# A change to a kernel

A Trainium2 kernel in raw Bass. Each change is traced through the code before it is run; then its result is given, and at the end why.

## The inputs

From the reference program:

~~~python
kernel_name = 'mk_macaron_d2_jaxref_r8_26ffb4'
~~~

The reference program's inputs, by name, type and shape:

~~~text
L0_attn_hidden_states: float32 [16, 256, 128]
L0_attn_attention_mask: int32 [4, 512]
L0_attn_Wq: float32 [128, 128]
L0_attn_bq: float32 [128]
L0_attn_Wqa: float32 [128, 128]
L0_attn_bqa: float32 [128]
L0_attn_Wk: float32 [128, 128]
L0_attn_bk: float32 [128]
L0_attn_Wka: float32 [128, 128]
L0_attn_bka: float32 [128]
L0_attn_Wv: float32 [128, 128]
L0_attn_bv: float32 [128]
L0_attn_gamma: float32 [128]
L0_attn_beta: float32 [128]
L0_ffn_gate_w: float32 [16, 128]
L0_ffn_w_gate_up: float32 [16, 128, 128]
L0_ffn_w_down: float32 [16, 64, 128]
L0_ffn_shared_w_gate: float32 [352, 128]
L0_ffn_shared_w_up: float32 [352, 128]
L0_ffn_shared_w_down: float32 [128, 352]
L0_ffn_shared_gate_w: float32 [1, 128]
L1_attn_Wq: float32 [128, 128]
L1_attn_bq: float32 [128]
L1_attn_Wk: float32 [128, 128]
L1_attn_bk: float32 [128]
L1_ffn_Wr1: float32 [64, 128]
L1_ffn_br1: float32 [64]
L1_ffn_Wr2: float32 [8, 64]
L1_ffn_br2: float32 [8]
L1_ffn_W1: float32 [8, 512, 128]
L1_ffn_b1: float32 [8, 512]
L1_ffn_W2: float32 [8, 128, 512]
L1_ffn_b2: float32 [8, 128]
~~~

## The kernel

This version passes the check below. Parts that the changes do not touch are left out, as marked.

~~~python
import math
from contextlib import ExitStack
import concourse.bass as bass
from concourse import mybir
ALU = mybir.AluOpType
ACT = mybir.ActivationFunctionType
F32 = mybir.dt.float32
F32R = mybir.dt.float32r
U32 = mybir.dt.uint32
AX_X = mybir.AxisListType.X
P = 128
D = 128
TILES = 4
GTOK = TILES * P
SEQ = 256
GROUPS = 8
E0, F0 = 16, 64
PAIRS = E0 // 2
# ... lines 19 to 21 left out
E1, H1 = 8, 512
CH1 = H1 // P
N1 = E1 * CH1
RING = 4
ALL = GROUPS * TILES
SLOTS = GTOK
TOKENS = GROUPS * GTOK
# ... lines 29 to 40 stand in the diff
BIG = 1.0e30
INV = float(D) ** -0.5
# ... lines 43 to 45 left out
W0_COLS = C_SD + len(SH_ROWS) * D
W0_PARTS = 4
# ... lines 48 to 58 stand in the diff
SMALL_COLS = 0
# ... lines 60 to 68 stand in the diff
    with ExitStack() as ctx:
        def sb(name, shape, dt=F32):
            return ctx.enter_context(nc.sbuf_tensor(name, shape, dt))
# ... lines 72 to 78 stand in the diff
                pass
            return high, sb(name + "_low", [P, cols], F32R), raw
        with nc.sbuf_tensor("staged", [P, STAGES, REC], F32R) as staged:
            pass
        w0h, w0l, w0raw = split_weights("w0", W0_COLS)
        with nc.sbuf_tensor("experts_raw", [P, E1, REC], F32) as experts_raw:
            pass
        experts = sb("experts", [P, E1, REC], F32R)
        work = sb("work", [P, 2, RING, GTOK])
        with nc.sbuf_tensor("attn", [P, 2, RING, GTOK], F32) as attn:
# ... lines 89 to 91 left out
        with nc.sbuf_tensor("ysb", [P, 2, BLOCKS, D], F32) as ysb:
            pass
        with nc.sbuf_tensor("sel_raw", [64, PAIRS + 2, P], F32) as sel_raw:
            pass
        sel = sb("sel", [64, PAIRS + 2, P], F32R)
        xn = sb("xn", [P, 2, TILES, D])
        xT = sb("xT", [P, 2, GTOK])
        xh, xl = sb("xh", [P, 2, GTOK], F32R), sb("xl", [P, 2, GTOK], F32R)
# ... lines 100 to 106 stand in the diff
        yT = sb("yT", [P, GTOK])
        hr = sb("hr", [65, GTOK])
        st = sb("st", [P, 2, TILES, 6])
        mv = sb("mv", [P, 2, TILES, 2])
# ... lines 111 to 117 stand in the diff
        hold = sb("hold", [P, 2])
        rt = sb("rt", [P, 8, TILES * (E0 + 1)])
        mx = sb("mx", [P, 8, TILES])
# ... lines 121 to 151 stand in the diff
        YB = [bank[3], bank[4]]
        Y0, CB, TB, RB = bank[4], bank[5], bank[6], bank[6]
# ... lines 154 to 162 stand in the diff
        s_raw1, s_raw2 = sem("s_w1_loaded"), sem("s_w2_loaded")
        s_w12h, s_w12l = sem("s_w12_high"), sem("s_w12_low")
        s_wh, s_wl = sem("s_weights_high"), sem("s_weights_low")
        s_mhalf, s_sel, s_hr1 = sem("s_minus_half"), sem("s_selectors"), sem("s_hr_ones")
        s_bhi, s_blo = sem("s_bias_rows_high"), sem("s_bias_rows_low")
        s_out = sem("s_out")
        s_ve, s_rstd, s_xn = sem("s_var_eps"), sem("s_rstd"), sem("s_xn")
        s_T, s_xh, s_xl = sem("s_xn_transposed"), sem("s_xT_high"), sem("s_xT_low")
        s_ct = sem("s_comb_transposed_copied")
        s_yT, s_xo = sem("s_yT"), sem("s_x_updated_by_ffn")
        s_oT = sem("s_out_transposed")
# ... lines 174 to 189 stand in the diff
        m_up, m_he, m_hiA, m_hiD, m_lo, m_Y = (sem("m_" + n) for n in ("up", "gelu_f", "high_act", "high_dve", "low", "down"))
        m_ye, m_yT, m_yo = (sem("m_" + n) for n in ("y_biased", "y_transposed", "y_rows"))
        m_yb = [sem(f"m_y_loaded{p}") for p in (0, 1)]
        A0N = ("ln", "ln_of_1", "one", "two", "ve1", "rstd1", "ve2", "rstd2", "xn", "T", "hT", "q", "k", "qt", "v", "qT", "kT", "l1",
               "d1", "vc", "e1", "wq", "pool", "mixed", "l2", "mixt", "d2", "e2", "w2", "pk")
        a0 = {n: sem("a0_" + n) for n in A0N}
        A1N = ("ln", "ln_of_1", "one", "two", "ve1", "rstd1", "xn", "xnc", "T", "xT", "q", "k", "qT", "kT", "s", "nmax", "e", "a",
               "aT", "aTc", "o")
        a1 = {n: sem("a1_" + n) for n in A1N}
        block = ctx.enter_context(nc.Block())
        def tile_of(g, j):
            return X[:, bass.ds(g * TILES + j, 1), :]
        def group_of(g):
# ... lines 203 to 208 stand in the diff
            if k < PAIRS:
                return w[:, C_D + k * D:C_D + (k + 1) * D]
# ... lines 211 to 219 left out
        def rows(k):
            return P if k < PAIRS else SH_ROWS[k - PAIRS]
        class Chain:
            def __init__(self, eng, s, base, n=0):
                self.eng, self.s, self.base, self.n = eng, s, base, n
            def mark(self, ins):
                self.n += 1
                ins.then_inc(self.s, 1)
            def need(self):
                self.eng.wait_ge(self.s, self.base + self.n)
        def ffn_groups(eng, f, kind, occ, back, finish, then=None, to=None):
# ... lines 231 to 255 left out
        def _(sp):
            sp.dma_start(X[:, 0:TILES, :], x_dram[:, 0:TILES, :]).then_inc(s_x0, 16)
            sp.dma_start(small[:, 0:FIRST_SMALL], small_in[:, 0:FIRST_SMALL]).then_inc(s_small, 16)
            for n in range(W0_PARTS):
                part = slice(n * W0_PART, (n + 1) * W0_PART)
                sp.dma_start(w0raw[:, part], w0_in[:, part]).then_inc(s_raw[n], 16)
# ... lines 262 to 289 stand in the diff
                sp.dma_start(staged[:, t % STAGES, :].bitcast(F32), experts[:, bass.ds(e, 1), :].bitcast(F32))\
                    .then_inc(m_w[t % STAGES], 16)
            def load_y(u, g):
                q = GROUPS * u + g
                if g == 0:
                    for p in (0, 1):
                        done = (MOE_TILES * (u + 1) + 1 - p) // 2
# ... lines 297 to 311 stand in the diff
                    load_y(u, g)
                    if u and g >= 2:
# ... lines 314 to 316 left out
            sp.wait_ge(s_out, 16 * GROUPS)
        @block.gpsimd
        def _(pool):
# ... lines 320 to 323 left out
            def power(s_in, s_done, n, p):
                pool.wait_ge(s_in, n + 1)
                nc.gpsimd.tensor_tensor(rstd[:, p, :], ve[:, p, :], mhalf[:], ALU.pow).then_inc(s_done, 1)
# ... lines 327 to 350 left out
            def step0(n, p, second, norm):
                if norm and second:
                    power(a0["ve2"], a0["rstd2"], n + 1, 1 - p)
                for k in (0, 1):
                    pool.wait_ge(s_w12h, n * 2 + k + 1)
                    high, low = slice(2 * k * H1, (2 * k + 1) * H1), slice((2 * k + 1) * H1, (2 * k + 2) * H1)
                    one = bass.ds(n, 1)
                    nc.gpsimd.tensor_tensor(experts[:, one, low], experts_raw[:, one, low], experts[:, one, high].bitcast(F32),
                                            ALU.subtract).then_inc(s_w12l, 1)
                if norm:
                    if isinstance(n, int) and n == GROUPS - 2:
                        power(s_ve, s_rstd, GROUPS, 0)
                    else:
                        power(a0["ve1"], a0["rstd1"], n + 2, p)
            def step1(n, p, second, norm):
                if norm and second:
# ... lines 367 to 411 stand in the diff
            ffn_groups(pool, 1, 0, 1, ffn0, none)
# ... lines 413 to 418 left out
        def _(act):
            A = nc.scalar.activation
            def w0_high(n):
                part = slice(n * W0_PART, (n + 1) * W0_PART)
                act.wait_ge(s_raw[n], 16)
                A(w0h[:, part], w0raw[:, part], ACT.Copy).then_inc(s_wh, 1)
            def take_xT(m, p):
                act.wait_ge(s_T, m + 1)
                A(xT[:, p, :], TB[:], ACT.Copy)
                A(xh[:, p, :], TB[:], ACT.Copy).then_inc(s_xh, 1)
# ... lines 429 to 474 left out
            def route_rows(u):
                for g in range(GROUPS):
                    q, p = GROUPS * u + g, g % 2
                    act.wait_ge(m_T, q + 1)
                    A(xT[:, p, :], TB[:], ACT.Copy).then_inc(m_xT, 1)
                    act.wait_ge(m_hid, q + 1)
                    if q:
# ... lines 482 to 488 stand in the diff
                    t = MOE_TILES * u + i
                    act.wait_ge(m_gT, t + 1)
                    A(xh[:, t % 2, :], TB[:], ACT.Copy).then_inc(m_xh, 1)
# ... lines 492 to 517 left out
            def attn0():
# ... lines 519 to 525 left out
                def step(n, p, second, norm):
# ... lines 527 to 532 left out
                    for k in (0, 1):
                        high, low = slice(2 * k * H1, (2 * k + 1) * H1), slice((2 * k + 1) * H1, (2 * k + 2) * H1)
# ... lines 535 to 551 left out
            def attn1():
# ... lines 553 to 556 left out
                def step(n, p, second, norm):
# ... lines 558 to 560 left out
                    A(attn[:, 0, p, :], bank[p][:], ACT.Identity, bias=cst("bq1")).then_inc(a1["qT"], 1)
# ... lines 562 to 565 left out
                    act.wait_ge(a1["xn"], n + 1)
                    if not (isinstance(n, int) and n < 2):
                        act.wait_ge(a1["o"], n - 1)
                    A(t4(comb_bc[:, p, :]), xn[:, p], ACT.Copy).then_inc(a1["xnc"], 1)
# ... lines 570 to 576 left out
                        ahead1(n + 1, 1 - p)
# ... lines 578 to 585 stand in the diff
            ffn_groups(act, 1, 0, 1, back0, finish0)
# ... lines 587 to 590 left out
        def _(pe):
# ... lines 592 to 596 left out
            def transpose4(dst, src, n=P):
                for j in range(TILES):
                    last = nc.tensor.transpose(dst[0:n, j * P:(j + 1) * P], src(j), ident)
                return last
# ... lines 601 to 689 left out
            def start_a0(n, p):
                pe.wait_ge(a0["hT"], n + 1)
                MM(bank[p][:], cst("wq"), xT[:, p, :], start=True, stop=True).then_inc(a0["q"], 1)
            def keys(n, p):
                MM(bank[2 + p][:], cst("wk"), xT[:, p, :], start=True, stop=True).then_inc(a0["k"], 1)
            def start_a1(n, p):
                pe.wait_ge(a1["xT"], n + 1)
                MM(bank[2 + p][:], cst("wk1"), xT[:, p, :], start=True, stop=True).then_inc(a1["k"], 1)
                if not (isinstance(n, int) and n < 2):
                    pe.wait_ge(a1["two"], n - 1)
                MM(bank[p][:], cst("wq1"), xT[:, p, :], start=True, stop=True).then_inc(a1["q"], 1)
# ... lines 701 to 707 stand in the diff
                    pe.wait_ge(a0["hT"], 1)
                out_T(s_yT, r + 1)
            def route_rows(u):
                def front(g):
                    q, p = GROUPS * u + g, g % 2
# ... lines 713 to 719 stand in the diff
                    pe.wait_ge(m_xT, q + 1)
                    if q:
                        pe.wait_ge(m_ge, q)
                    MM(bank[7][0:64, :], cst("wr1"), xT[:, p, :], start=True, stop=True).then_inc(m_hid, 1)
# ... lines 724 to 733 left out
                    if q:
                        pe.wait_ge(m_pos, q)
# ... lines 736 to 745 left out
            def moe(u):
                pe.wait_ge(s_ones, 1)
# ... lines 748 to 757 stand in the diff
                    n = t * CH1 + c
# ... lines 759 to 798 left out
            def tok_major(dst, src, w, bias=None):
                if bias is not None:
                    row = brow[:, bias, :].unsqueeze(1).broadcast_to([64, TILES, D])
# ... lines 802 to 806 left out
            def attn0():
                tri0, tri1 = cst("tri0"), cst("tri1")
# ... lines 809 to 867 left out
            def attn1():
                def weights_T(n, p):
                    pe.wait_ge(a1["a"], n + 1)
                    for j in range(TILES):
                        for h in (0, 1):
                            at = (j % 2) * SEQ + h * P
# ... lines 874 to 914 left out
            pe.wait_ge(s_hr1, 1)
# ... lines 916 to 922 left out
        def _(dve):
            V = nc.vector
# ... lines 925 to 930 stand in the diff
                V.tensor_tensor(w0l[:, part], w0raw[:, part], w0h[:, part].bitcast(F32), ALU.subtract).then_inc(s_wl, 1)
# ... lines 932 to 934 left out
            def variance(ch, src, p):
# ... lines 936 to 943 left out
                ch.mark(last)
                yield
# ... lines 946 to 954 stand in the diff
                yield from variance(ch, lambda j: tile_of(g, j), p)
                plus_eps(p).then_inc(s_ve, 1)
            def norm_of(m, g, p):
                dve.wait_ge(s_rstd, m + 1)
                normed(lambda j: tile_of(g, j), p).then_inc(s_xn, 1)
            def split(m, p):
                dve.wait_ge(s_xh, m + 1)
                V.tensor_tensor(xl[:, p, :], TB[:], xh[:, p, :].bitcast(F32), ALU.subtract).then_inc(s_xl, 1)
            def tab(i, w):
                return rt[:, i, 0:TILES * w].rearrange("p (j e) -> p j e", j=TILES)
            def route_max(ch, s, r, E, w):
# ... lines 966 to 972 left out
                ins = V.tensor_tensor(tab(0, E), lg[:, :, 0:E], over(rmx[:, 0, :], E), ALU.subtract)
# ... lines 974 to 1046 left out
            def all_of(steps):
                for _ in steps:
                    pass
# ... lines 1050 to 1093 left out
                normed(lambda j: tile_of(n, j), p).then_inc(a1["xn"], 1)
# ... lines 1095 to 1140 left out
            def in_turns(*all_steps):
                left = list(all_steps)
# ... lines 1143 to 1214 left out
            def attn1():
# ... lines 1216 to 1241 left out
                def update(n, p):
                    dve.wait_ge(s["o"], n + 1)
                    V.tensor_tensor(group_of(n), group_of(n), t4(bank[p][:]), ALU.add).then_inc(s["two"], 1)
# ... lines 1245 to 1258 left out
            mch = Chain(dve, m_chain, 0)
            def then(ins):
# ... lines 1261 to 1266 stand in the diff
                        last = V.bn_stats(st[:, p, j, :], tile_of(g, j))
                    then(last)
                    for j in range(TILES):
                        last = V.bn_aggr(mv[:, p, j, :], st[:, p, j, :])
                    then(last)
# ... lines 1272 to 1282 stand in the diff
                    for j in range(TILES):
                        last = V.max(top[:, g * TILES + j, :], bank[5][:, j * 32:j * 32 + E1])
                    then(last)
# ... lines 1286 to 1291 stand in the diff
                                         top_f[:].unsqueeze(2).broadcast_to([P, 2 * TILES, E1]), ALU.is_equal))
                    ins = V.tensor_tensor(mask[:, p], chosen[:, :, 0, :], chosen[:, :, 1, :], ALU.add)
# ... lines 1294 to 1296 left out
                    V.tensor_tensor(so_far[:, g + 1, :], so_far[:, g, :], in_group[:], ALU.add).then_inc(m_sofar, 1)
                    dve.wait_ge(m_sofar, q + 1)
                def place(g):
                    q = GROUPS * u + g
                    dve.wait_ge(m_rank, q + 1)
# ... lines 1302 to 1342 stand in the diff
                tile_list(u)
                shares(u)
                def low_x(i):
                    t = MOE_TILES * u + i
                    dve.wait_ge(m_xh, t + 1)
                    V.tensor_tensor(xl[:, t % 2, :], TB[:], xh[:, t % 2, :].bitcast(F32), ALU.subtract).then_inc(m_xl, 1)
                def rows_out(i):
                    t = MOE_TILES * u + i
                    dve.wait_ge(m_yT, t + 1)
# ... lines 1352 to 1359 stand in the diff
                    t = MOE_TILES * u + i
                    n = t * CH1 + c
# ... lines 1362 to 1364 left out
                        dve.wait_ge(m_hiA, t * NA + HI_BY_ACT.index(c) + 1)
                    else:
# ... lines 1367 to 1396 stand in the diff
            ffn_groups(dve, 1, 0, 1, back0, finish)
# ... lines 1398 to 1401 left out
def kernel(**inputs):
# ... lines 1403 to 1425 left out
    wr2 = np.concatenate([a["L1_ffn_Wr2"].T, a["L1_ffn_br2"][None, :]], axis=0)
    parts = {
# ... lines 1428 to 1441 left out
        "iota": np.broadcast_to(np.tile(np.arange(E1), 2 * TILES), (P, 2 * TILES * E1)),
        "region": np.broadcast_to(np.tile(np.arange(E1) * TOKENS, TILES), (P, TILES * E1)),
# ... lines 1444 to 1449 stand in the diff
    shared_down = np.zeros((len(SH_ROWS) * P, D), np.float32)
    shared_down[:SHARED] = a["L0_ffn_shared_w_down"].T
# ... lines 1452 to 1456 left out
    ], axis=1)
    w1 = a["L1_ffn_W1"].transpose(2, 0, 1).reshape(D, -1)
    w2 = a["L1_ffn_W2"].transpose(0, 2, 1).reshape(E1 * CH1, P, D).transpose(1, 0, 2).reshape(P, -1)
# ... lines 1460 to 1471 stand in the diff
    args.append(nc.dram_tensor("out", arrays["x"].shape, F32, kind="ExternalOutput").ap())
    program(nc, *args)
    r = run(nc, [arrays], core_ids=[0])
    return r.results[0]["out"]
~~~

## The check

Each version is built for the chip and then run in the instruction-level simulator with its race detector on. The run must end, and the outputs must be finite and agree with the reference within bounds. A version can fail by a data race, a semaphore race, a deadlock, NaN or inf, wrong values, a read of memory that it has not written, or a refusal by the build. The simulator fills memory that was never written with NaN and refuses most reads of bytes that still belong to an earlier tile. The race detector takes semaphore waits and drains, with what follows from them, as order. Queue order serves between TensorE's matmuls and transposes, except in the row-tile case below; on another engine it does not order a compute instruction's write after an earlier compute instruction's read, whatever the distance. It also counts as data races, when nothing orders them, two engines on one PSUM bank and 32-partition quadrant, reads included; two matmuls from different row tiles of one tiling mode into one bank and quadrant; and two Pool instructions in which different Q7 cores both read or both write the same 16 partitions, the cores being counted from each operand's start partition. A wait on an engine's compute instruction covers its earlier compute instructions. Most reads of SBUF or PSUM bytes last written under another tensor's name are refused, padding included.

## Change 1, to the kernel above

~~~diff
--- before.py
+++ after.py
@@ -29,12 +29,13 @@
 MOE_TILES = (2 * TOKENS + E1 * (SLOTS - 1)) // SLOTS
 BLOCKS = SLOTS // P
 STAGES = 4
-IDX_RING = 8
-XG_RING = 4
+XG_RING = 3
+ROW_RING = 3
+ROW = D + 4
 REC = 4 * H1 + 8
 B1_AT, B2_AT = 4 * H1, 4 * H1 + CH1
-TAB_ROWS = (E1 + 1) * TOKENS
-Y_ROWS = 2 * TOKENS + TAB_ROWS
+SLOT_ROWS = (E1 + 1) * TOKENS
+Y_ROWS = 2 * TOKENS + 2 * SLOTS
 LO = 32
 HI_BY_ACT = (1, 3)
 EPS = 1e-5
@@ -48,11 +49,10 @@
 W0_PART = W0_COLS // W0_PARTS
 SMALL = [
     ("ident", P), ("gate0", E0 + 1), ("tie", TILES * E0),
-    ("wr1", 64), ("wr2", E1), ("br1", 1), ("gamma", 1), ("beta", 1),
-    ("bq", 1), ("bk", 1), ("wq", D), ("wqa", D), ("wk", D), ("wka", D), ("wv", D), ("bqa_row", D),
-    ("bka_row", D), ("bv_row", D), ("wq1", D), ("wk1", D), ("bq1", 1), ("bk1", 1), ("tri0", SEQ),
-    ("tri1", P), ("before", P), ("iota", 2 * TILES * E1), ("region", TILES * E1), ("upto", E1 * E1),
-    ("first_of", MOE_TILES * E1), ("quarter_of", MOE_TILES),
+    ("wr1", 64), ("wr2", E1), ("br1", 1), ("wq1", D), ("wk1", D), ("bq1", 1), ("bk1", 1), ("before", P), ("iota", 2 * TILES * E1), ("region", TILES * E1), ("upto", E1 * E1),
+    ("first_of", MOE_TILES * E1), ("quarter_of", MOE_TILES), ("slot", BLOCKS), ("spare", MOE_TILES * BLOCKS),
+    ("gamma", 1), ("beta", 1), ("bq", 1), ("bk", 1), ("wq", D), ("wqa", D), ("wk", D), ("wka", D), ("wv", D),
+    ("bqa_row", D), ("bka_row", D), ("bv_row", D), ("tri0", SEQ), ("tri1", P),
 ]
 FIRST_SMALL = P + E0 + 1 + TILES * E0
 SMALL_AT = {}
@@ -60,9 +60,9 @@
 for _n, _w in SMALL:
     SMALL_AT[_n] = (SMALL_COLS, _w)
     SMALL_COLS += _w
-def program(nc, x_in, small_in, sel_in, w0_in, w1_in, w2_in, bias_in, ids_in, empty_in, out):
-    tables = [nc.dram_tensor(f"slots{u}", (TAB_ROWS // BLOCKS, 2 * BLOCKS), U32) for u in (0, 1)]
-    normed_rows = nc.dram_tensor("normed_rows", (TOKENS, D), F32)
+ATTN0_AT = SMALL_AT["gamma"][0]
+def program(nc, x_in, small_in, sel_in, w0_in, w1_in, w2_in, bias_in, ids_in, out):
+    slot_rows = nc.dram_tensor("slot_rows", (SLOT_ROWS // BLOCKS, BLOCKS * ROW), F32)
     y_rows = nc.dram_tensor("y_rows", (Y_ROWS, D), F32)
     x_dram = x_in.rearrange("a (b p) d -> p (a b) d", p=P)
     out_dram = out.rearrange("a (b p) d -> p (a b) d", p=P)
@@ -72,7 +72,38 @@
         def sem(name):
             return ctx.enter_context(nc.semaphore(name))
         X = sb("x_sb", [P, GROUPS * TILES, D])
-        small = sb("small_sb", [P, SMALL_COLS])
+        small = sb("small_sb", [P, ATTN0_AT])
+        with ExitStack() as over_attn0:
+            def rsb(name, shape, dt=F32):
+                return over_attn0.enter_context(nc.sbuf_tensor(name, shape, dt))
+            to_row = rsb("to_row", [P, 4, BLOCKS], U32)
+            to_f = rsb("to_f", [P, 2, BLOCKS])
+            dn = rsb("dn", [P, 2, E1])
+            left = rsb("left", [P, 2, MOE_TILES])
+            live = rsb("live", [P, 3, MOE_TILES, BLOCKS])
+            pos = rsb("pos", [P, ROW_RING, TILES, 2], U32)
+            top = rsb("top", [P, ALL, E1])
+            top_at = rsb("top_at", [P, TILES, E1], U32)
+            top_f = rsb("top_f", [P, 2 * TILES])
+            chosen = rsb("chosen", [P, TILES, 2, E1])
+            mask = rsb("mask", [P, 2, TILES, E1])
+            rank = rsb("rank", [P, TILES, E1])
+            at = rsb("at", [P, TILES, 2, E1])
+            pos_f = rsb("pos_f", [P, TILES, 2])
+            in_group = rsb("in_group", [P, E1])
+            below = rsb("below", [P, ALL, E1])
+            esum = rsb("esum", [P, 2, ALL])
+            share = rsb("share", [P, 2, ALL])
+            n_int = rsb("n_int", [P, 2, E1], U32)
+            upto_t = rsb("upto_t", [P, E1, E1])
+            cum = rsb("cum", [P, 2, E1])
+            past = rsb("past", [P, MOE_TILES, E1])
+            skip = rsb("skip", [P, MOE_TILES, E1])
+            tile_f = rsb("tile_f", [P, 3, MOE_TILES])
+            tile_u = rsb("tile_u", [P, 2, MOE_TILES], U32)
+        small0 = sb("attn0_sb", [P, SMALL_COLS - ATTN0_AT])
+        brow = sb("brow", [64, 3, D], F32R)
+        spill = sb("spill", [P, 96])
         def split_weights(name, cols):
             high = sb(name + "_high", [P, cols], F32R)
             with nc.sbuf_tensor(name + "_raw", [P, cols], F32) as raw:
@@ -100,7 +131,7 @@
         with nc.sbuf_tensor("ysT", [P, 2, SLOTS], F32) as ysT:
             pass
         combT = sb("combT", [64, 2, GTOK], F32R)
-        with nc.sbuf_tensor("xg", [P, XG_RING, BLOCKS, D], F32) as xg:
+        with nc.sbuf_tensor("xg", [P, XG_RING, BLOCKS, ROW], F32) as xg:
             pass
         comb_bc = sb("comb_bc", [P, 2, GTOK])
         term = sb("term", [P, 2, GTOK])
@@ -111,7 +142,6 @@
         ve = sb("ve", [P, 2, TILES])
         rstd = sb("rstd", [P, 2, TILES])
         mhalf = sb("mhalf", [P, TILES])
-        brow = sb("brow", [64, 3, D], F32R)
         euler = sb("euler", [P, TILES * E1])
         gates = sb("gates", [P, 3, 2 * TILES])
         cm = sb("cm", [P, TILES, P], F32R)
@@ -121,31 +151,11 @@
         rmx = sb("rmx", [P, 8, TILES])
         rsum = sb("rsum", [P, 2, TILES])
         rinv = sb("rinv", [P, 2, TILES])
-        ids = sb("ids", [P, ALL, 2, 2], U32)
-        idx = sb("idx", [P, IDX_RING, 2 * BLOCKS], U32)
-        pos = sb("pos", [P, ALL, 2], U32)
+        ids = sb("ids", [P, ALL], U32)
+        row = sb("row", [P, ROW_RING, TILES, ROW])
+        n_next = sb("n_next", [P, E1 + 1])
         ones = sb("ones", [P, P])
-        top = sb("top", [P, ALL, E1])
-        top_at = sb("top_at", [P, TILES, E1], U32)
-        top_f = sb("top_f", [P, 2 * TILES])
-        chosen = sb("chosen", [P, TILES, 2, E1])
-        mask = sb("mask", [P, 2, TILES, E1])
-        rank = sb("rank", [P, TILES, E1])
-        at = sb("at", [P, TILES, 2, E1])
-        pos_f = sb("pos_f", [P, TILES, 2])
-        in_group = sb("in_group", [P, E1])
         so_far = sb("so_far", [P, GROUPS + 1, E1])
-        below = sb("below", [P, ALL, E1])
-        expd = sb("expd", [P, ALL, E1])
-        esum = sb("esum", [P, 2, ALL])
-        share = sb("share", [P, 2, ALL])
-        n_int = sb("n_int", [P, 2, E1], U32)
-        upto_t = sb("upto_t", [P, E1, E1])
-        cum = sb("cum", [P, 2, E1])
-        past = sb("past", [P, MOE_TILES, E1])
-        skip = sb("skip", [P, MOE_TILES, E1])
-        tile_f = sb("tile_f", [P, 2, MOE_TILES])
-        tile_u = sb("tile_u", [P, 2, MOE_TILES], U32)
         bank = [ctx.enter_context(nc.psum_tensor(f"bank{i}", [P, GTOK], F32)) for i in range(8)]
         GATE, UP = bank[0:2], bank[2:4]
         RINGB = [bank[0], bank[1], bank[2], bank[7]]
@@ -154,9 +164,11 @@
         CB2 = [bank[5], bank[7]]
         def cst(name, rows=P):
             a, w = SMALL_AT[name]
+            if a >= ATTN0_AT:
+                return small0[0:rows, a - ATTN0_AT:a - ATTN0_AT + w]
             return small[0:rows, a:a + w]
         ident = cst("ident")
-        B_ROWS = SMALL_AT["bqa_row"][0]
+        B_ROWS = SMALL_AT["bqa_row"][0] - ATTN0_AT
         s_small, s_small2, s_sel_raw = sem("s_first_small_loaded"), sem("s_small_loaded"), sem("s_sel_loaded")
         s_x0, s_x1 = sem("s_first_x_loaded"), sem("s_x_loaded")
         s_raw = [sem(f"s_w0_raw{n}_loaded") for n in range(W0_PARTS)]
@@ -174,16 +186,15 @@
         r0 = {n: sem("s0_" + n) for n in ("chain", "logits", "d", "exp", "comb", "combT")}
         s_up, s_silu, s_t, s_u, s_uh, s_ul, s_dn = (sem("s0_" + n) for n in ("up", "silu", "gated", "scaled", "high", "low", "down"))
         s_gate, s_cb = sem("s0_gate"), sem("s0_comb_bc")
+        s_row0, s_zero = sem("s_row_ring_zero"), sem("s_slot_rows_zero")
         s_ids, s_tail, s_ones = sem("s_ids_loaded"), sem("s_expert_biases_loaded"), sem("s_ones")
-        s_empty = sem("s_tables_empty")
         m_chain, m_x = sem("m_chain"), sem("m_x_updated")
         m_ve, m_rstd, m_xn, m_T, m_xT = (sem("m_" + n) for n in ("var_eps", "rstd", "xn", "transposed", "xT"))
         m_hid, m_ge, m_lg, m_mask, m_rank, m_pos = (sem("m_" + n) for n in ("hidden", "gelu_r", "logits", "mask", "rank", "pos"))
-        m_st = [sem(f"m_xn_stored{p}") for p in (0, 1)]
-        m_tab = [sem(f"m_table{u}_written") for u in (0, 1)]
+        m_rows = [sem(f"m_rows_sent{b}") for b in range(ROW_RING)]
+        m_ids, m_live, m_to = sem("m_row_ids"), sem("m_live_slots"), sem("m_result_rows")
         m_sofar, m_cnt, m_tile, m_below, m_exp = (sem("m_" + n) for n in ("so_far", "counts", "tile_list", "below", "exp"))
         m_w = [sem(f"m_staged{b}") for b in range(STAGES)]
-        m_ix = [sem(f"m_idx{b}") for b in range(IDX_RING)]
         m_xg = [sem(f"m_gathered{b}") for b in range(XG_RING)]
         m_sc = [sem(f"m_scattered{p}") for p in (0, 1)]
         m_gT, m_xh, m_xl = (sem("m_" + n) for n in ("gathered_T", "xg_high", "xg_low"))
@@ -203,6 +214,8 @@
             return X[:, bass.ts(g, TILES), :]
         def t4(ap):
             return ap.rearrange("p (j d) -> p j d", j=TILES)
+        def y_pair(p):
+            return work[:, 1, 2 * p:2 * p + 2, :].rearrange("p a (b k d) -> p (a b) (k d)", k=2, d=D)
         def over(col, n):
             return col.unsqueeze(2).broadcast_to([P, TILES, n])
         def down_w(w, k):
@@ -262,28 +275,29 @@
                 if n == 1:
                     sp.dma_start(sel_raw[:], sel_in).then_inc(s_sel_raw, 16)
             sp.dma_start(X[:, TILES:, :], x_dram[:, TILES:, :]).then_inc(s_x1, 16)
-            sp.dma_start(small[:, FIRST_SMALL:], small_in[:, FIRST_SMALL:]).then_inc(s_small2, 16)
+            sp.dma_start(small[:, FIRST_SMALL:], small_in[:, FIRST_SMALL:ATTN0_AT]).then_inc(s_small2, 16)
+            sp.dma_start(small0[:], small_in[:, ATTN0_AT:]).then_inc(s_small2, 16)
             sp.dma_start(experts_raw[:, :, H1:2 * H1], w1_in.rearrange("p (e c) -> p e c", e=E1)).then_inc(s_raw1, 16)
             sp.dma_start(experts_raw[:, :, 3 * H1:4 * H1], w2_in.rearrange("p (e c) -> p e c", e=E1)).then_inc(s_raw2, 16)
             sp.dma_start(experts[:, :, 4 * H1:].bitcast(F32), bias_in).then_inc(s_tail, 16)
-            sp.dma_start(ids[:].rearrange("p a s c -> p (a s c)"), ids_in).then_inc(s_ids, 16)
-            for table in tables:
-                sp.dma_start(table[:], empty_in).then_inc(s_empty, 16)
-            def store_rows(u, g):
-                q = GROUPS * u + g
-                sp.wait_ge(m_xn, q + 1)
-                rows_of = normed_rows[g * GTOK:(g + 1) * GTOK, :].rearrange("(j p) d -> p j d", p=P)
-                sp.dma_start(rows_of, xn[:, g % 2]).then_inc(m_st[g % 2], 16)
+            sp.dma_start(ids[:], ids_in).then_inc(s_ids, 16)
+            sp.wait_ge(s_row0, 1)
+            zeros = row[:].rearrange("p b j c -> p (b j c)").unsqueeze(1).broadcast_to([P, SLOT_ROWS // P // (ROW_RING * TILES), ROW_RING * TILES * ROW])
+            sp.dma_start(slot_rows[:].rearrange("(p n a) c -> p n (a c)", p=P, a=ROW_RING * TILES // BLOCKS), zeros).then_inc(s_zero, 16)
             def stage(u, i):
                 t = MOE_TILES * u + i
                 if i == 0:
                     sp.wait_ge(m_tile, u + 1)
-                    sp.wait_ge(m_tab[u], 16 * 2 * ALL)
                     sp.wait_ge(s_tail, 16)
-                row = sp.value_load(tile_u[0:1, 0, i:i + 1], min_val=0, max_val=TAB_ROWS // BLOCKS - P)
-                if t >= IDX_RING:
-                    sp.wait_ge(m_sc[t % 2], 16 * BLOCKS * ((t - IDX_RING) // 2 + 1))
-                sp.dma_start(idx[:, t % IDX_RING, :], tables[u][bass.ds(row, P), :]).then_inc(m_ix[t % IDX_RING], 16)
+                    for b in range(ROW_RING):
+                        groups = len(range(b, GROUPS * (u + 1), ROW_RING))
+                        sp.wait_ge(m_rows[b], 16 * 2 * TILES * groups)
+                at_row = sp.value_load(tile_u[0:1, 0, i:i + 1], min_val=0, max_val=SLOT_ROWS // BLOCKS - P)
+                if t >= XG_RING:
+                    sp.wait_ge(m_gT, t - XG_RING + 1)
+                    sp.wait_ge(m_to, t - XG_RING + 1)
+                sp.dma_start(xg[:, t % XG_RING].rearrange("p b d -> p (b d)"), slot_rows[bass.ds(at_row, P), :])\
+                    .then_inc(m_xg[t % XG_RING], 16)
                 e = sp.value_load(tile_u[0:1, 1, i:i + 1], min_val=0, max_val=E1 - 1)
                 if t >= STAGES:
                     sp.wait_ge(m_ye, t - STAGES + 1)
@@ -297,15 +311,12 @@
                         sp.wait_ge(m_sc[p], 16 * BLOCKS * done)
                 if g >= 2:
                     sp.wait_ge(m_x, q - 1)
-                for k in (0, 1):
-                    src = y_rows[k * TOKENS + g * GTOK:k * TOKENS + (g + 1) * GTOK, :].rearrange("(j p) d -> p j d", p=P)
-                    sp.dma_start(t4(work[:, 1, 2 * (g % 2) + k, :]), src).then_inc(m_yb[g % 2], 16)
+                src = y_rows[2 * g * GTOK:2 * (g + 1) * GTOK, :].rearrange("(j p k) d -> p j (k d)", p=P, k=2)
+                sp.dma_start(y_pair(g % 2), src).then_inc(m_yb[g % 2], 16)
             def store_out(g):
                 sp.wait_ge(m_x, GROUPS + g + 1)
                 sp.dma_start(out_dram[:, g * TILES:(g + 1) * TILES, :], group_of(g)).then_inc(s_out, 16)
             for u in (0, 1):
-                for g in range(GROUPS):
-                    store_rows(u, g)
                 for i in range(MOE_TILES):
                     stage(u, i)
                 for g in range(GROUPS):
@@ -367,45 +378,30 @@
                     power(a1["ve1"], a1["rstd1"], n + 1, 1 - p)
             front0(0, 0, 0, 0)
             def route_rows(u):
+                to = slot_rows[:].rearrange("a (b c) -> (a b) c", c=ROW)
+                pool.wait_ge(s_zero, 16)
                 power(m_ve, m_rstd, GROUPS * u, 0)
+                power(m_ve, m_rstd, GROUPS * u + 1, 1)
                 for g in range(GROUPS):
                     q = GROUPS * u + g
-                    if g + 1 < GROUPS:
-                        power(m_ve, m_rstd, q + 1, 1 - g % 2)
-                    if q == 0:
-                        pool.wait_ge(s_ids, 16)
-                        pool.wait_ge(s_empty, 32)
+                    if g + 2 < GROUPS:
+                        power(m_ve, m_rstd, q + 2, g % 2)
+                    pool.wait_ge(m_ids, q + 1)
                     pool.wait_ge(m_pos, q + 1)
-                    rows_of = tables[u][:].rearrange("a (b c) -> (a b) c", c=2)
-                    for j in range(g * TILES, (g + 1) * TILES):
+                    for j in range(TILES):
                         for k in (0, 1):
-                            nc.gpsimd.indirect_dma_start(rows_of, bass.IndirectOffsetOnAxis(pos[:, j, k:k + 1], 0),
-                                                         ids[:, j, k, :], None).then_inc(m_tab[u], 16)
-            def gather(u, i):
-                t = MOE_TILES * u + i
-                if i == 0:
-                    for p in (0, 1):
-                        pool.wait_ge(m_st[p], 16 * (GROUPS // 2) * (u + 1))
-                pool.wait_ge(m_ix[t % IDX_RING], 16 * (t // IDX_RING + 1))
-                if t >= XG_RING:
-                    pool.wait_ge(m_gT, t - XG_RING + 1)
-                for b in range(BLOCKS):
-                    nc.gpsimd.indirect_dma_start(xg[:, t % XG_RING, b, :], None, normed_rows[:],
-                                                 bass.IndirectOffsetOnAxis(idx[:, t % IDX_RING, 2 * b:2 * b + 1], 0))\
-                        .then_inc(m_xg[t % XG_RING], 16)
+                            nc.gpsimd.indirect_dma_start(to, bass.IndirectOffsetOnAxis(pos[:, q % ROW_RING, j, k:k + 1], 0),
+                                                         row[:, q % ROW_RING, j, :], None).then_inc(m_rows[q % ROW_RING], 16)
             def scatter(u, i):
                 t = MOE_TILES * u + i
+                pool.wait_ge(m_to, t + 1)
                 pool.wait_ge(m_yo, t + 1)
                 for b in range(BLOCKS):
-                    nc.gpsimd.indirect_dma_start(y_rows[:], bass.IndirectOffsetOnAxis(idx[:, t % IDX_RING, 2 * b + 1:2 * b + 2], 0),
+                    nc.gpsimd.indirect_dma_start(y_rows[:], bass.IndirectOffsetOnAxis(to_row[:, t % 4, b:b + 1], 0),
                                                  ysb[:, t % 2, b, :], None).then_inc(m_sc[t % 2], 16)
             def moe(u):
                 route_rows(u)
-                for i in range(XG_RING - 1):
-                    gather(u, i)
                 for i in range(MOE_TILES):
-                    if i + XG_RING - 1 < MOE_TILES:
-                        gather(u, i + XG_RING - 1)
                     scatter(u, i)
             ffn_groups(pool, 0, 0, 0, ffn0, none, to=0)
             attn_groups(pool, step0, lambda n, p: route_exp(GROUPS))
@@ -482,7 +478,7 @@
                         act.wait_ge(m_lg, q)
                     A(hr[0:64, :], bank[7][0:64, :], ACT.Gelu, bias=cst("br1", 64)).then_inc(m_ge, 1)
                 act.wait_ge(m_below, u + 1)
-                A(expd[:], below[:], ACT.Exp).then_inc(m_exp, 1)
+                A(below[:], below[:], ACT.Exp).then_inc(m_exp, 1)
             def moe(u):
                 route_rows(u)
                 def high_x(i):
@@ -578,8 +574,8 @@
                 ahead1(0, 0)
                 attn_groups(act, step, transposed)
             front0(0, 0, 0, 0)
-            act.wait_ge(s_small2, 16)
-            A(brow[:].rearrange("p b d -> p (b d)"), small[0:64, B_ROWS:B_ROWS + 3 * D], ACT.Copy).then_inc(s_bhi, 1)
+            act.wait_ge(s_small2, 32)
+            A(brow[:].rearrange("p b d -> p (b d)"), small0[0:64, B_ROWS:B_ROWS + 3 * D], ACT.Copy).then_inc(s_bhi, 1)
             act.wait_ge(s_hr1, 1)
             ffn_groups(act, 0, 0, 0, back0, finish0, to=0)
             attn0()
@@ -701,7 +697,7 @@
             def finish0(m, r, g):
                 down0(r, g % 2, N0 - 1)
                 if m == GROUPS - 1:
-                    pe.wait_ge(s_small2, 16)
+                    pe.wait_ge(s_small2, 32)
                     pe.wait_ge(s_blo, 1)
                     start_a0(0, 0)
                     keys(0, 0)
@@ -713,7 +709,7 @@
                     pe.wait_ge(m_xn, q + 1)
                     if q:
                         pe.wait_ge(m_xT, q)
-                    transpose4(TB, lambda j: xn[:, p, j, :]).then_inc(m_T, 1)
+                    transpose4(TB, lambda j: row[:, q % ROW_RING, j, 0:D]).then_inc(m_T, 1)
                 front(0)
                 for g in range(GROUPS):
                     q, p = GROUPS * u + g, g % 2
@@ -748,10 +744,10 @@
                 route_rows(u)
                 def gathered_T(i):
                     t = MOE_TILES * u + i
-                    pe.wait_ge(m_xg[t % XG_RING], 16 * BLOCKS * (t // XG_RING + 1))
+                    pe.wait_ge(m_xg[t % XG_RING], 16 * (t // XG_RING + 1))
                     if t:
                         pe.wait_ge(m_xl, t)
-                    transpose4(TB, lambda b: xg[:, t % XG_RING, b, :]).then_inc(m_gT, 1)
+                    transpose4(TB, lambda b: xg[:, t % XG_RING, b, 0:D]).then_inc(m_gT, 1)
                 def up(k):
                     i, c = divmod(k, CH1)
                     t = MOE_TILES * u + i
@@ -925,6 +921,8 @@
             V.memset(hr[64:65, :], 1.0).then_inc(s_hr1, 1)
             V.memset(cm[:].bitcast(F32), 0.0).then_inc(s_xo, 1)
             V.memset(so_far[:, 0, :], 0.0).then_inc(s_hr1, 1)
+            V.memset(n_next[:, E1:], 0.0).then_inc(s_hr1, 1)
+            V.memset(row[:], 0.0).then_inc(s_row0, 1)
             def w0_low(n):
                 part = slice(n * W0_PART, (n + 1) * W0_PART)
                 dve.wait_ge(s_wh, n + 1)
@@ -946,9 +944,10 @@
                 ch.need()
             def plus_eps(p):
                 return V.tensor_scalar(ve[:, p, :], mv[:, p, :, 1], EPS, None, ALU.add)
-            def normed(src, p):
+            def normed(src, p, to=None):
+                to = xn[:, p] if to is None else to
                 for j in range(TILES):
-                    last = V.tensor_scalar(xn[:, p, j:j + 1, :], src(j), mv[:, p, j, 0:1], rstd[:, p, j:j + 1],
+                    last = V.tensor_scalar(to[:, j:j + 1, 0:D], src(j), mv[:, p, j, 0:1], rstd[:, p, j:j + 1],
                                            ALU.subtract, ALU.mult)
                 return last
             def stats(ch, m, g, p):
@@ -1261,6 +1260,8 @@
                 mch.mark(ins)
                 mch.need()
             def route_rows(u):
+                if u == 0:
+                    dve.wait_ge(s_zero, 16)
                 def head(g):
                     p = g % 2
                     for j in range(TILES):
@@ -1272,11 +1273,12 @@
                     plus_eps(p).then_inc(m_ve, 1)
                 def norm(g):
                     q, p = GROUPS * u + g, g % 2
+                    b = q % ROW_RING
                     dve.wait_ge(m_rstd, q + 1)
-                    if q >= 2:
-                        dve.wait_ge(m_st[p], 16 * (q // 2))
-                        dve.wait_ge(m_T, q - 1)
-                    normed(lambda j: tile_of(g, j), p).then_inc(m_xn, 1)
+                    if q >= ROW_RING:
+                        dve.wait_ge(m_rows[b], 16 * 2 * TILES * (q // ROW_RING))
+                        dve.wait_ge(m_T, q - ROW_RING + 1)
+                    normed(lambda j: tile_of(g, j), p, row[:, b]).then_inc(m_xn, 1)
                 def choose(g):
                     q, p = GROUPS * u + g, g % 2
                     dve.wait_ge(m_lg, q + 1)
@@ -1286,6 +1288,8 @@
                     for j in range(TILES):
                         last = V.max_index(top_at[:, j, :], top[:, g * TILES + j, :], bank[5][:, j * 32:j * 32 + E1])
                     then(last)
+                    V.tensor_copy(row[:, q % ROW_RING, :, D].bitcast(U32), ids[:, g * TILES:(g + 1) * TILES])
+                    V.tensor_copy(row[:, q % ROW_RING, :, D + 1].bitcast(U32), top_at[:, :, 0]).then_inc(m_ids, 1)
                     then(V.tensor_copy(top_f[:].rearrange("p (j k) -> p j k", j=TILES), top_at[:, :, 0:2]))
                     iota = cst("iota").rearrange("p (n e) -> p n e", e=E1)
                     then(V.tensor_tensor(chosen[:].rearrange("p j k e -> p (j k) e"), iota,
@@ -1302,41 +1306,60 @@
                     then(V.tensor_tensor(rank[:].rearrange("p j e -> p (j e)"), bank[4][:, 0:TILES * E1], cst("region"), ALU.add))
                     then(V.tensor_tensor(at[:], chosen[:], rank[:].unsqueeze(2).broadcast_to([P, TILES, 2, E1]), ALU.mult))
                     then(V.tensor_reduce(pos_f[:], at[:], AX_X, ALU.add))
-                    V.tensor_copy(pos[:, g * TILES:(g + 1) * TILES, :], pos_f[:]).then_inc(m_pos, 1)
+                    V.tensor_copy(pos[:, q % ROW_RING], pos_f[:]).then_inc(m_pos, 1)
                 if u == 0:
                     dve.wait_ge(s_xo, 1 + 2 * GROUPS)
+                    dve.wait_ge(s_ids, 16)
                 head(0)
+                head(1)
                 norm(0)
                 for g in range(GROUPS):
                     if g + 1 < GROUPS:
-                        head(g + 1)
                         norm(g + 1)
+                    if g + 2 < GROUPS:
+                        head(g + 2)
                     choose(g)
                     place(g)
             def tile_list(u):
                 dve.wait_ge(m_cnt, u + 1)
+                V.tensor_copy(n_next[:, 0:E1], bank[7][:, 0:E1])
                 then(V.tensor_scalar(n_int[:, 0, :], bank[7][:, 0:E1], float(SLOTS - 1), None, ALU.add))
                 then(V.tensor_scalar(n_int[:, 1, :], n_int[:, 0, :], 0xFFFFFFFF - (SLOTS - 1), None, ALU.bitwise_and))
                 then(V.tensor_tensor(upto_t[:], cst("upto").rearrange("p (a b) -> p a b", a=E1),
                                      n_int[:, 1, :].unsqueeze(1).broadcast_to([P, E1, E1]), ALU.mult))
                 then(V.tensor_reduce(cum[:, 0, :], upto_t[:], AX_X, ALU.add))
                 V.tensor_scalar(cum[:, 1, :], n_int[:, 1, :], -1.0, float(TOKENS), ALU.mult, ALU.add)
-                then(V.tensor_tensor(past[:], cst("first_of").rearrange("p (i e) -> p i e", e=E1),
-                                     cum[:, 0, :].unsqueeze(1).broadcast_to([P, MOE_TILES, E1]), ALU.is_ge))
+                first_of = cst("first_of").rearrange("p (i e) -> p i e", e=E1)
+                def over_tiles(ap):
+                    return ap.unsqueeze(1).broadcast_to([P, MOE_TILES, E1])
+                then(V.tensor_tensor(past[:], first_of, over_tiles(cum[:, 0, :]), ALU.is_ge))
                 V.tensor_reduce(tile_f[:, 0, :], past[:], AX_X, ALU.add)
-                then(V.tensor_tensor(skip[:], past[:], cum[:, 1, :].unsqueeze(1).broadcast_to([P, MOE_TILES, E1]), ALU.mult))
+                then(V.tensor_tensor(skip[:], past[:], over_tiles(cum[:, 1, :]), ALU.mult))
                 then(V.tensor_reduce(tile_f[:, 1, :], skip[:], AX_X, ALU.add))
                 V.tensor_scalar(tile_u[:, 1, :], tile_f[:, 0, :], float(E1 - 1), None, ALU.min)
                 V.scalar_tensor_tensor(tile_u[:, 0, :], tile_f[:, 1, :], 1.0 / BLOCKS, cst("quarter_of"), ALU.mult,
                                        ALU.add).then_inc(m_tile, 1)
+                then(V.tensor_tensor(dn[:, 0, :], n_next[:, 1:], n_next[:, 0:E1], ALU.subtract))
+                then(V.tensor_tensor(dn[:, 1, :], dn[:, 0, :], n_int[:, 1, :], ALU.add))
+                then(V.tensor_tensor(skip[:], past[:], over_tiles(dn[:, 1, :]), ALU.mult))
+                then(V.tensor_reduce(left[:, 0, :], skip[:], AX_X, ALU.add))
+                then(V.tensor_scalar(left[:, 1, :], left[:, 0, :], n_next[:, 0:1], None, ALU.add))
+                then(V.scalar_tensor_tensor(left[:, 0, :], first_of[:, :, 0], -1.0, left[:, 1, :], ALU.mult, ALU.add))
+                slot = cst("slot").unsqueeze(1).broadcast_to([P, MOE_TILES, BLOCKS])
+                left_of = left[:, 0, :].unsqueeze(2).broadcast_to([P, MOE_TILES, BLOCKS])
+                spare = cst("spare").rearrange("p (i b) -> p i b", b=BLOCKS)
+                then(V.tensor_tensor(live[:, 0], slot, left_of, ALU.is_lt))
+                V.tensor_scalar(live[:, 1], live[:, 0], -1.0, None, ALU.mult)
+                V.scalar_tensor_tensor(live[:, 2], live[:, 0], 0.0, spare, ALU.is_equal, ALU.mult).then_inc(m_live, 1)
+                dve.wait_ge(m_live, u + 1)
             def shares(u):
                 V.tensor_tensor(below[:], top[:], top[:, :, 0].unsqueeze(2).broadcast_to([P, ALL, E1]),
                                 ALU.subtract).then_inc(m_below, 1)
                 dve.wait_ge(m_exp, u + 1)
-                then(V.tensor_reduce(esum[:, 0, :], expd[:], AX_X, ALU.add))
+                then(V.tensor_reduce(esum[:, 0, :], below[:], AX_X, ALU.add))
                 then(V.reciprocal(esum[:, 1, :], esum[:, 0, :]))
                 for k in (0, 1):
-                    last = V.scalar_tensor_tensor(share[:, k, :], expd[:, :, k], 0.5, esum[:, 1, :], ALU.mult, ALU.mult)
+                    last = V.scalar_tensor_tensor(share[:, k, :], below[:, :, k], 0.5, esum[:, 1, :], ALU.mult, ALU.mult)
                 then(last)
             def moe(u):
                 route_rows(u)
@@ -1352,8 +1375,24 @@
                     if t >= 2:
                         dve.wait_ge(m_sc[t % 2], 16 * BLOCKS * (t // 2))
                     V.tensor_scalar(ysb[:, t % 2].rearrange("p b d -> p (b d)"), bank[5][:], 1.0, None, ALU.mult).then_inc(m_yo, 1)
+                def result_rows(i):
+                    t = MOE_TILES * u + i
+                    tail = xg[:, t % XG_RING, :, D:D + 2].bitcast(U32)
+                    dve.wait_ge(m_xg[t % XG_RING], 16 * (t // XG_RING + 1))
+                    if t >= 4:
+                        dve.wait_ge(m_sc[t % 2], 16 * BLOCKS * (t // 2 - 1))
+                    mch.mark(V.scalar_tensor_tensor(to_f[:, 0, :], tail[:, :, 1], tile_f[:, 0, i:i + 1], tail[:, :, 0],
+                                                    ALU.is_equal, ALU.subtract))
+                    yield
+                    mch.need()
+                    mch.mark(V.tensor_tensor(to_f[:, 1, :], to_f[:, 0, :], live[:, 1, i, :], ALU.mult))
+                    yield
+                    mch.need()
+                    V.tensor_tensor(to_row[:, t % 4, :], to_f[:, 1, :], live[:, 2, i, :], ALU.add).then_inc(m_to, 1)
                 low_x(0)
+                all_of(result_rows(0))
                 low_x(1)
+                all_of(result_rows(1))
                 NA, ND = len(HI_BY_ACT), CH1 - len(HI_BY_ACT)
                 for k in range(MOE_TILES * CH1):
                     i, c = divmod(k, CH1)
@@ -1367,30 +1406,32 @@
                         V.tensor_scalar(h, he, 1.0, None, ALU.mult).then_inc(m_hiD, 1)
                         dve.wait_ge(m_hiD, t * ND + c // 2 + 1)
                     V.tensor_tensor(l, he, h.bitcast(F32), ALU.subtract).then_inc(m_lo, 1)
-                    if c == 0 and 1 <= i < MOE_TILES - 1:
-                        low_x(i + 1)
+                    if 1 <= i < MOE_TILES - 1:
+                        if c == 0:
+                            low_x(i + 1)
+                            targets = result_rows(i + 1)
+                        next(targets, None)
                     if c == 3 and i:
                         rows_out(i - 1)
                 rows_out(MOE_TILES - 1)
                 for g in range(GROUPS):
                     q = GROUPS * u + g
-                    dve.wait_ge(m_yb[g % 2], 16 * 2 * (q // 2 + 1))
+                    dve.wait_ge(m_yb[g % 2], 16 * (q // 2 + 1))
+                    y = y_pair(g % 2)
                     for j in range(TILES):
                         T = g * TILES + j
-                        y = lambda k: work[:, 1, 2 * (g % 2) + k, j * D:(j + 1) * D]
-                        mch.mark(V.scalar_tensor_tensor(X[:, T, :], y(0), share[:, 0, T:T + 1], X[:, T, :], ALU.mult, ALU.add))
+                        mch.mark(V.scalar_tensor_tensor(X[:, T, :], y[:, j, 0:D], share[:, 0, T:T + 1], X[:, T, :], ALU.mult, ALU.add))
                     mch.need()
                     for j in range(TILES):
                         T = g * TILES + j
-                        y = lambda k: work[:, 1, 2 * (g % 2) + k, j * D:(j + 1) * D]
-                        last = V.scalar_tensor_tensor(X[:, T, :], y(1), share[:, 1, T:T + 1], X[:, T, :], ALU.mult, ALU.add)
+                        last = V.scalar_tensor_tensor(X[:, T, :], y[:, j, D:], share[:, 1, T:T + 1], X[:, T, :], ALU.mult, ALU.add)
                     last.then_inc(m_x, 1)
                 dve.wait_ge(m_x, GROUPS * (u + 1))
             front0(0, 0, 0, 0)
-            dve.wait_ge(s_small2, 16)
+            dve.wait_ge(s_small2, 32)
             dve.wait_ge(s_bhi, 1)
             low = brow[LO:, :, :].rearrange("p b d -> p (b d)")
-            V.tensor_tensor(low, small[LO:64, B_ROWS:B_ROWS + 3 * D], low.bitcast(F32), ALU.subtract).then_inc(s_blo, 1)
+            V.tensor_tensor(low, small0[LO:64, B_ROWS:B_ROWS + 3 * D], low.bitcast(F32), ALU.subtract).then_inc(s_blo, 1)
             ffn_groups(dve, 0, 0, 0, back0, finish, to=0)
             dve.wait_ge(s_xo, 1 + GROUPS)
             attn0()
@@ -1444,6 +1485,9 @@
         "upto": np.broadcast_to(np.tril(np.ones((E1, E1))).reshape(-1), (P, E1 * E1)),
         "first_of": np.broadcast_to(np.repeat(np.arange(MOE_TILES) * SLOTS, E1), (P, MOE_TILES * E1)),
         "quarter_of": np.broadcast_to(np.arange(MOE_TILES) * (SLOTS // BLOCKS), (P, MOE_TILES)),
+        "slot": np.arange(SLOTS).reshape(P, BLOCKS),
+        "spare": 2 * TOKENS + np.tile(np.arange(SLOTS).reshape(P, BLOCKS), MOE_TILES)
+                 + np.repeat(np.arange(MOE_TILES) % 2 * SLOTS, BLOCKS)[None, :],
     }
     small = np.concatenate([np.asarray(parts[n], np.float32) for n, _ in SMALL], axis=1)
     gu = a["L0_ffn_w_gate_up"]
@@ -1460,12 +1504,9 @@
     biases = np.zeros((P, E1, 8), np.float32)
     biases[:, :, 0:CH1] = a["L1_ffn_b1"].reshape(E1, CH1, P).transpose(2, 0, 1)
     biases[:, :, CH1] = a["L1_ffn_b2"].T
-    token = np.arange(TOKENS).reshape(ALL, P).T
-    ids = np.stack([np.stack([token, token + k * TOKENS], axis=-1) for k in (0, 1)], axis=2).astype(np.uint32)
-    empty = np.zeros((TAB_ROWS // BLOCKS, BLOCKS, 2), np.uint32)
-    empty[:, :, 1] = 2 * TOKENS + np.arange(TAB_ROWS).reshape(-1, BLOCKS)
+    ids = (2 * np.arange(TOKENS).reshape(ALL, P).T + 1).astype(np.uint32)
     arrays = {"x": a["L0_attn_hidden_states"], "small_all": small, "sel_of": sel0, "w0_all": w0, "w1_all": w1, "w2_all": w2,
-              "biases_of": biases, "ids_of": ids.reshape(P, -1), "empty_of": empty.reshape(-1, 2 * BLOCKS)}
+              "biases_of": biases, "ids_of": ids}
     arrays = {k: np.ascontiguousarray(v) for k, v in arrays.items()}
     nc = bacc.Bacc("TRN2", target_bir_lowering=False, num_devices=1)
     args = [nc.dram_tensor(n, v.shape, mb.dt.from_np(v.dtype), kind="ExternalInput").ap() for n, v in arrays.items()]
~~~

### Trace

1. The hunks, in order.
 - Constants: XG_RING 3, ROW_RING 3, ROW 132, SLOT_ROWS 36864, Y_ROWS 9216.
 - SMALL is reordered, with `slot` and `spare` added; columns from `gamma` on go to `small0`.
 - DRAM: one `slot_rows` replaces the tables and `normed_rows`.
 - SBUF: routing tensors are overlaid on `small0`, `brow`, `spill`; `row`, `n_next` are new; `xg` is resized; `idx`, `expd` go.
 - Semaphores: s_row0, s_zero, m_rows, m_ids, m_live, m_to come in.
 - SP: a zero fill and direct `xg` loads. Pool: row DMAs, and scatters through `to_row`.
 - ACT: exp in place. PE: transposes of `row` and `xg[..., 0:D]`.
 - DVE: norm into `row`, live counts, `result_rows`, paired y.
 - Host arrays.

2. Overlay size. MOE_TILES = (8192+4088)//512 = 23. In words the overlay holds to_row 16, to_f 8, dn 16, left 46, live 276, pos 24, top 256, top_at 32, top_f 8, chosen 64, mask 64, rank 32, at 64, pos_f 8, in_group 8, below 256, esum 64, share 64, n_int 16, upto_t 64, cum 16, past 184, skip 184, tile_f 69, tile_u 46. The sum is 1885. With each tensor padded to 32 bytes it is 1896. The cover is small0 1412 (padded 1416) + 384 + 96 = 1896. `w0_high` is therefore not reached under either count.

3. Overlay lifetime. Could attention 0 still read `small0` or `brow`? The first overlay write in `moe(0)` follows `dve.wait_ge(s_xo, 1 + 2 * GROUPS)`, after the second FFN. Printed attn1 code names wq1, wk1, bq1, bk1, all in `small`. Most of lines 553-576 and 869-914 is left out; nothing printed reads `small0` there. Each overlay region read later (to_f, live, left, dn, top_at) is written in full under its own name; tile_f's third row is never read.

4. Space. Removed or moved out: about 7952 bytes. Added: row 6336, ids 128, n_next 36 padded to 64, spill 384, slot and spare 384, in all 7296. The total shrinks. `xg` is 3·4·132·4 = 6336 bytes, below its former 8192.

5. Zero fill. Destination: 9216 rows = 128·24·3, each part 3·528 = 1584 elements. Source: broadcast 36864/128/12 = 24 of 12·132 = 1584. Shapes agree. `V.memset(row[:], 0.0)` increments s_row0, which SP waits on; Pool and DVE wait for s_zero 16 before sending or rewriting. The 24 long runs per partition stay far below the descriptor limit the Trainium skill gives for DMAs from SP.

6. Row ring. norm(q=3) waits m_rows[0] ≥ 16·8·1 = 128, exactly the eight DMAs of q=0, and m_T ≥ 1. q=8 waits m_rows[2] ≥ 256 (q=2, 5). `pos` slot q%3 is rewritten in `place`, after that wait. The stage waits use group counts 3, 3, 2 for u=0 and 6, 5, 5 for u=1; all outstanding increments are included, so no partial count can pass. m_ids follows the norm and both tail copies on DVE, and Pool waits for it.

7. Does `head(g+2)` overwrite mv or ve parity p too early? Its bn_stats ends in `then`, whose wait covers norm(g), before bn_aggr writes mv. Pool's read of ve preceded m_rstd, which norm(g) awaited. Pool's power(q+2) follows m_ve, which follows that same covered read of rstd. Pool at iteration g-1 issues power(q+1), needing only head(g+1), printed before choose(g-1). No cycle.

8. Tile list. dn[e] = n[e+1] - n[e] + n_int[e]. Summed over passed experts, plus n[0], minus the start, this is the remaining count of the current expert. For past = 8, n_next[8] = 0, so the result is ≤ 0 and no slot is live. n_next[8] was set by a memset long before. Every dependent pair has `then` between; `left[:, 0]` is rewritten after its reader was waited on. The largest unused tile starts at 32768 + 11264 - 8192 = 35840, ending at 36352, inside 36864.

9. Result rows. The tail holds 2t+1 and the first expert. (first == e) - (2t+1), times -live, gives 2t for the first choice and 2t+1 for the second; dead slots get spare, 8192 to 9215. Values stay under 2^24, so the fp32 ALU the Trainium skill describes keeps them exact. The dead tail is zero or an old finite id, multiplied by 0. The slot order 4p+b matches the load of four slots per partition.

10. Spare rows across tiles. i and i+2 share them, but rows_out(t+2) waits for scatter t before m_yo. Since 23 is odd, i=22 of u=0 and i=0 of u=1 share too; `load_y` waited on all m_sc and DVE waited on m_yb between. Closed.

11. xg ring. Load t=3 waits m_gT ≥ 1 and m_to ≥ 1, so PE and DVE have finished slot 0. m_xg gets 16 per load, and the waits ask 16·(t//3+1). to_row for t=4 waits m_sc[0] ≥ 64, scatter 0. At loop i, result_rows(i+1) needs scatter i-3, whose rows_out came earlier, and load i+1, behind m_ye of tile i-4 only. No deadlock. The generator steps at c = 0, 1, 2; i runs 1 to 21, covering targets 2 to 22.

12. to_f has one buffer. The next write of to_f[1] comes after an `mch.need` on an instruction later than its last reader. Closed.

13. xg over comb_bc. In u=1, m_tile comes from DVE after attn1, and each load fills a whole slot, so the bytes carry xg's name. attn1's ACT writes follow a1 xn from DVE, after the last tail reads.

14. y_pair: strides 512 and 256 merge to four rows of 256; the source is (j p k). m_yb takes 16 per load, waits 16·(q//2+1). s_small2 has two loads and printed waits of 32. The exp in place is elementwise, ordered by m_below and m_exp. U32 copies into `row` columns are same-width and legal in SBUF. `at_row` avoids shadowing `row`.

15. No fault was followed to failure. The riskiest access is DVE's rewrite of `row` and `pos` while Pool's DMAs read them; `dve.wait_ge(m_rows[b], 16 * 2 * TILES * (q // ROW_RING))` closes it. Remaining doubt lies in left-out attn1 readers of moved constants. The forecast is a pass.

Verdict before the run: it passes the check (chance of passing: 82 in 100).

### Result

The version passed the check. It also gave the right result on a Trainium2 chip.

## Why change 1 passed

A near version produced NaN or inf:

~~~text
NonfiniteError: slot_rows has 16632 nan elements, 24.609375%
~~~

From that version to this one:

~~~diff
--- before.py
+++ after.py
@@ -187,4 +187,5 @@
         s_up, s_silu, s_t, s_u, s_uh, s_ul, s_dn = (sem("s0_" + n) for n in ("up", "silu", "gated", "scaled", "high", "low", "down"))
         s_gate, s_cb = sem("s0_gate"), sem("s0_comb_bc")
+        s_row0, s_zero = sem("s_row_ring_zero"), sem("s_slot_rows_zero")
         s_ids, s_tail, s_ones = sem("s_ids_loaded"), sem("s_expert_biases_loaded"), sem("s_ones")
         m_chain, m_x = sem("m_chain"), sem("m_x_updated")
@@ -281,4 +282,7 @@
             sp.dma_start(experts[:, :, 4 * H1:].bitcast(F32), bias_in).then_inc(s_tail, 16)
             sp.dma_start(ids[:], ids_in).then_inc(s_ids, 16)
+            sp.wait_ge(s_row0, 1)
+            zeros = row[:].rearrange("p b j c -> p (b j c)").unsqueeze(1).broadcast_to([P, SLOT_ROWS // P // (ROW_RING * TILES), ROW_RING * TILES * ROW])
+            sp.dma_start(slot_rows[:].rearrange("(p n a) c -> p n (a c)", p=P, a=ROW_RING * TILES // BLOCKS), zeros).then_inc(s_zero, 16)
             def stage(u, i):
                 t = MOE_TILES * u + i
@@ -376,4 +380,5 @@
             def route_rows(u):
                 to = slot_rows[:].rearrange("a (b c) -> (a b) c", c=ROW)
+                pool.wait_ge(s_zero, 16)
                 power(m_ve, m_rstd, GROUPS * u, 0)
                 power(m_ve, m_rstd, GROUPS * u + 1, 1)
@@ -918,5 +923,5 @@
             V.memset(so_far[:, 0, :], 0.0).then_inc(s_hr1, 1)
             V.memset(n_next[:, E1:], 0.0).then_inc(s_hr1, 1)
-            V.memset(row[:, :, :, D:], 0.0).then_inc(s_hr1, 1)
+            V.memset(row[:], 0.0).then_inc(s_row0, 1)
             def w0_low(n):
                 part = slice(n * W0_PART, (n + 1) * W0_PART)
@@ -1256,4 +1261,6 @@
                 mch.need()
             def route_rows(u):
+                if u == 0:
+                    dve.wait_ge(s_zero, 16)
                 def head(g):
                     p = g % 2
~~~

The weakest place is the dead slots. `stage` loads whole tiles with `slot_rows[bass.ds(at_row, P), :]`: 128 rows of 4·132 = 528 values, live or not. Routing writes only the chosen slots, so the rest must already hold finite bytes. The fill into `slot_rows` supplies them, sourced from `zeros` after `V.memset(row[:], 0.0)` and `sp.wait_ge(s_row0, 1)`. `pool.wait_ge(s_zero, 16)` keeps row DMAs after the fill; `dve.wait_ge(s_zero, 16)` keeps DVE from rewriting `row` while the fill reads it.

The near version had no fill and cleared only `row[:, :, :, D:]`. Its message fits one tile load: 128·528 = 67584 elements, 24.609375% is 16632, and 16632/132 = 126 whole rows. Likely one tile had 386 live and 126 never-written slots; the message does not name the load.

Masking would not rescue such a row: `live[:, 1]` masks only the target index made from the tail, which is read as U32, and nothing masks the 128 data columns.

The deciding rule comes from the task's check and the message: never-written memory is NaN, and in a float32 DRAM buffer it is caught when a DMA reads it. The passing kernel before the change prefilled its tables from `empty_in`, whose token entries were 0, and gathered `normed_rows`, which was stored in full. The new version ran correctly on the chip; the near version was not run there.

The trace in hindsight. Step 5 decided it, with step 9: the fill covers all 9216 rows, is ordered both ways, and leaves "The dead tail is zero or an old finite id". Neither says that the 128 data columns of dead slots also needed it.

Step 11 is false in "behind m_ye of tile i-4 only": load i+1 also waits for `m_gT` and `m_to` to reach i-1, which is tile i-2. Both come earlier, so its no-deadlock finding stands.

Step 3 is also loose in listing bk1 among the names in printed attn1 code: the printed lines read `wq1`, `wk1` and `bq1`, and `bk1` appears only in `SMALL`. Steps 3 and 13 rested on left-out lines, in attention 1 and in the order of the calls. The result settles the doubt about moved constants for this run.

To carry over. When a change replaces an index-driven gather by loading fixed-size blocks of a sparsely written DRAM buffer, check that every byte of the block, dead slots and data columns included, is written before the first load, and that the fill is ordered against the later row writes and against reuse of its source.
